# A change to a kernel

A Trainium2 kernel in raw Bass. Each change is traced through the code before it is run; then its result is given, and at the end why.

## The inputs

From the reference program:

~~~python
kernel_name = 'mk_gnn_ffn_d1_gnn_r8_0b0455'
~~~

The reference program's inputs, by name, type and shape:

~~~text
x: float32 [1250, 768]
src: int32 [20000]
dst: int32 [20000]
L0_gnn_W_fc: float32 [64, 64]
L0_gnn_attn_l: float32 [12, 64]
L0_gnn_attn_r: float32 [12, 64]
L0_gnn_W_res: float32 [64, 64]
L0_ffn_gate_w: float32 [32, 768]
L0_ffn_W1: float32 [32, 768, 256]
L0_ffn_b1: float32 [32, 256]
L0_ffn_W2: float32 [32, 256, 256]
L0_ffn_b2: float32 [32, 256]
L0_ffn_W3: float32 [32, 256, 256]
L0_ffn_b3: float32 [32, 256]
L0_ffn_Wl: float32 [32, 256, 768]
L0_ffn_bl: float32 [32, 768]
~~~

## The kernel

This version passes the check below. Parts that the changes do not touch are left out, as marked.

~~~python
from contextlib import ExitStack
import concourse.bass as bass
from concourse import mybir
ALU = mybir.AluOpType
ACT = mybir.ActivationFunctionType
AX = mybir.AxisListType
F32 = mybir.dt.float32
BF16 = mybir.dt.bfloat16
F16 = mybir.dt.float16
I32 = mybir.dt.int32
U32 = mybir.dt.uint32
RMAX = bass.bass_isa.ReduceOp.max
P = 128
SLOPE = 0.2
LN_EPS = 1e-5
GSIZE = 2
WIN = 48
CRING = 8
WSTEP = CRING // GSIZE
WRING = 2
SRING = 4
ACAST = 6
BIAS1 = 4
NEG = 4
WSLOTS = 4
MAX_RANGE = 80.0
MAX_COUNT = 256.0
FAR = 8192.0
class Chain:
    def __init__(self, eng, sem):
        self.eng, self.sem, self.n = eng, sem, 0
    def link(self, ins):
        ins.then_inc(self.sem, 1)
        self.n = self.n + 1
        self.eng.wait_ge(self.sem, self.n)
def at_col(a, i):
    return a[:, i:i + 1] if isinstance(i, int) else a[:, bass.ds(i, 1)]
def at_mid(a, i):
    return a[:, i] if isinstance(i, int) else a[:, bass.ds(i, 1)].squeeze(1)
def run(eng, n, body, chain=None, links=0, first=False):
    n0 = chain.n if chain else 0
    if first:
        body(0, False)
    with eng.Fori(int(first), n - 1) as q:
        if chain:
            chain.n = n0 + q * links
        body(q, False)
    if chain:
        chain.n = n0 + (n - 1) * links
    body(n - 1, True)
def gnn_moe_kernel(nc, x, src, dst, W_fc, attn_l, attn_r, W_res, gate_w,
                   W1, b1, W2, b2, W3, b3, Wl, bl, out, h2_dram, y_dram, res_dram):
    N, F = x.shape
    H, D = attn_l.shape
    E = src.shape[0]
    NX, _, HID = W1.shape
    NT = -(-N // P)
    NP = NT * P
    LAST = N - (NT - 1) * P
    C6 = F // P
    HC = HID // P
    ET = E // P
    EREM = E - ET * P
    ETP = 160
    ET1 = ETP - P
    NG = ETP // GSIZE
    CW = NP + WIN
    KW = NT * WIN
    D1 = D + 1
    ITS = [(0, NT // 2), (NT // 2, NT)]
    PART = NT // 2 * P
    MORE = -(-N // WIN)
    OT = 2 * N // P
    assert NT == 10 and F == 768 and H == 12 and D == 64 and NX == 32 and HID == 256
    with ExitStack() as ctx:
        def sb(name, shape, dt=F32):
            return ctx.enter_context(nc.sbuf_tensor(name, shape, dt))
        def sem(name):
            return ctx.enter_context(nc.semaphore(name))
        banks = [ctx.enter_context(nc.psum_tensor(f"bank{i}", [P, 512], F32)) for i in range(6)]
        duo = ctx.enter_context(nc.psum_tensor("duo", [P, 2, 512], F32))
        ft = sb("ft", [P, NT * H * D1])
# ... lines 83 to 85 left out
        agg = sb("agg", [P, NT * H * D1])
# ... lines 87 to 109 left out
        base = c_mem[:, 0:NT * F].rearrange("p (t f) -> p t f", t=NT)
        def bias_bank(t, i):
            return banks[(1 + 2 * (t % 3) + i) % 6][:, 0:F // 2]
        wslot = [w_mem[:, :], cbf_mem[:, 0:16 * HID], xp_mem[:, 0:16 * HID],
                 c_mem[:, NT * F:NT * F + 16 * HID]]
        w1s = [w[:, 0:C6 * HID].rearrange("p (c m) -> p c m", c=C6) for w in wslot]
        w2s = [w[:, 6 * HID:8 * HID].rearrange("p (c m) -> p c m", c=HC) for w in wslot]
        w3s = [w[:, 8 * HID:10 * HID].rearrange("p (c m) -> p c m", c=HC) for w in wslot]
        wls = [w[:, 10 * HID:16 * HID].rearrange("p (c m) -> p c m", c=HC) for w in wslot]
        xg = [ft[:, F * i:F * (i + 1)] for i in range(2)]
        xgT = [ft[:, F * (2 + i):F * (3 + i)].rearrange("p (c n) -> p c n", c=C6) for i in range(2)]
        ys = [ft[:, F * (4 + i):F * (5 + i)] for i in range(2)]
        hid = [[ft[:, F * 6 + HID * (3 * i + k):F * 6 + HID * (3 * i + k + 1)]
                .rearrange("p (c n) -> p c n", c=HC) for i in range(2)] for k in range(3)]
        YR = 4
        ypair = [agg[:, 2 * F * i:2 * F * (i + 1)] for i in range(YR)]
        xres = [[ft[:, F * (4 + 2 * k + i):F * (5 + 2 * k + i)] for i in range(2)] for k in range(2)]
        def carve(mem, at_float, shape, dt=F32, parts=P):
            n = 1
            for d in shape:
                n *= d
            a = mem[0:parts, at_float:at_float + n]
            if dt != F32:
                a = a.bitcast(dt)
            if len(shape) > 1:
                names = "abcd"[:len(shape)]
                a = a.rearrange(f"p ({' '.join(names)}) -> p {' '.join(names)}",
                                **{c: d for c, d in zip(names[:-1], shape)})
            return a
# ... lines 139 to 146 left out
        bdn = carve(agg, o, [2, P])
        bd = carve(agg, o + 2 * P, [2, P])
        at = carve(agg, o + 4 * P, [C6, 2 * H])
        bda = carve(agg, o + 4 * P + C6 * 2 * H, [C6, 2 * H])
        pen2 = carve(xp_mem, CRING * (P + KW) // 2 + 4 * P, [ETP])
        gate_n = carve(w_mem, 0, [F], parts=NX)
        bn = carve(w_mem, F, [3, HID], parts=NX)
        o = 16 * HID
        mk = carve(cbf_mem, o, [NT, 2, NX])
        o += NT * 2 * NX
        lg, ex, rk, gm = [carve(cbf_mem, o + NT * NX * i, [NT, NX]) for i in range(4)]
        sla = carve(xp_mem, 16 * HID, [4, P])
        o = 16 * HID + 4 * P
        msum, macc = [carve(xp_mem, o + NT * NX // 2 * i, [NT * NX // 2])
                      .bitcast(BF16).rearrange("p (t n) -> p t n", t=NT) for i in range(2)]
        slb = carve(ft, 8 * F, [NT, 2, 2, NX])
        rkm = carve(ft, 8 * F + NT * 4 * NX, [NT, NX])
        c_in = cbf_mem[:, 3 * NP:4 * NP].rearrange("p (t n) -> p t n", t=NT)
        c_row, none_row, e_row, p_row = [cbf_mem[:, i * NP:(i + 1) * NP] for i in range(4)]
        p_t = cbf_mem[:, 4 * NP:5 * NP].rearrange("p (t n) -> p t n", t=NT)
        o = 2 * F
        ov_a = carve(agg, 0, [P])
        ov_b = carve(agg, P, [2, OT])
        ov_v = carve(agg, 2 * P, [2, OT])
        ov_f = carve(agg, 3 * P, [OT])
        ov_s, ov_g = [carve(agg, 3 * P + 32 * i, [OT], I32) for i in (1, 2)]
        ov_rank_i, ov_hi_i, ov_lo_i = [carve(agg, 4 * P + 128 + 32 * i, [NT, 2], I32) for i in range(3)]
        ov_hi, ov_lo, ov_ge, ov_base = [carve(agg, 4 * P + 224 + 32 * i, [NT, 2]) for i in range(4)]
        ov_n, ov_first, ov_end = [carve(agg, 7 * P + 32 * i, [NX]) for i in range(3)]
        ov_ni = carve(agg, 7 * P + 96, [NX], I32)
        ov_tab = carve(agg, 8 * P, [OT, NX])
        ov_tab2 = carve(agg, 8 * P + OT * NX, [OT, NX])
        ov_ex = carve(agg, 8 * P + 2 * OT * NX, [OT])
        ov_exi = carve(agg, 8 * P + 2 * OT * NX + 32, [OT], I32)
        ov_m = carve(agg, 8 * P + 2 * OT * NX + 64, [NT, NX])
        iota_o = carve(agg, 8 * P + 2 * OT * NX + 64 + NT * NX, [OT])
        ident = sb("ident", [P, P])
        ones_f = sb("ones_f", [P, P])
        ones_b = sb("ones_b", [P, P], BF16)
        before = sb("before", [P, P], BF16)
# ... lines 187 to 232 left out
        ex1 = sb("ex1", [P, NT])
        pr = sb("pr", [P, 2, NT])
        psum_pr = sb("psum_pr", [P, NT])
        wk = sb("wk", [P, NT, 2])
        rank = sb("rank", [P, NT, 2])
        slot_v = sb("slot_v", [P, 2, NX])
        slot_f = sb("slot_f", [P, NX])
        slot_s = sb("slot_s", [P, NX], I32)
        slot_g = sb("slot_g", [P, NX], I32)
        gi = [sb(f"gi{i}", [P, 1], I32) for i in range(2)]
        so = [sb(f"so{i}", [P, 1], I32) for i in range(2)]
        (const_ready, pool_chain, dve_chain, edges_zeroed, edges_in, gnnw_zeroed, gnnw_in, small_in,
         edges_float, edges_turned, lo_ready, lo_spread, key_ready, oha_ready, ohb_ready, window_done,
         window_added, counts_ready, bd_turned, bd_ready, bda_done, bda_ready, var1_ready, sd1_ready, var2_ready, sd2_ready, h_ready, h_turned, hT_ready,
         ft_done, ft_ready, res_copied, red_ready, allr_ready, fa_ready, e_made, e_ready, a2_turned, a2T_ready,
         small_turned, smallT_ready, a2m_ready, a2_spread, a2b_ready, compared, mask_ready, x_made, hi_ready,
         rest_made, mid_ready, xp_ready, sums_done, t2_ready, sums_added, x1_ready, h2_ready, h2_turned,
         h2T_ready, logits_done, logits_read, ex_in, ex_lg, ex_made, ex_ready, m_ready, rank_done, gm_ready, gm_turned,
         gmT_ready, sl_ready, slots_done, slots_ready, bias_done, base_ready, xg_zeroed, xg_turned, xgT_a,
         xgT_d, l1_done, g1_ready, l2_done, g2_ready, l3_done, z_ready, l4a_done, l4_done, ya_ready,
         yd_ready, gathers_begun, scatters_begun, neg_ready, ft_free, rden_ready, scaled, maxed, maxed_index, counts_added, counts_zeroed, const2_ready, far_ready, far_all_ready, flag1_ready, more_step, flag2_ready, wide_step, attention_done, rank_max_ready, rank_all_ready, flag3_ready, extra_step, ex_in_w, ex_in_x, ex_out,
         sum_ready, out_done) = [sem(n) for n in (
             "const_ready pool_chain dve_chain edges_zeroed edges_in gnnw_zeroed gnnw_in small_in "
             "edges_float edges_turned lo_ready lo_spread key_ready oha_ready ohb_ready window_done "
# ... lines 257 to 260 left out
             "h2T_ready logits_done logits_read ex_in ex_lg ex_made ex_ready m_ready rank_done gm_ready gm_turned "
             "gmT_ready sl_ready slots_done slots_ready bias_done base_ready xg_zeroed xg_turned xgT_a "
             "xgT_d l1_done g1_ready l2_done g2_ready l3_done z_ready l4a_done l4_done ya_ready "
             "yd_ready gathers_begun scatters_begun neg_ready ft_free rden_ready scaled maxed maxed_index counts_added counts_zeroed const2_ready far_ready far_all_ready flag1_ready more_step flag2_ready wide_step attention_done rank_max_ready rank_all_ready flag3_ready extra_step ex_in_w ex_in_x ex_out "
             "sum_ready out_done").split()]
        x_in = [sem(f"x_in{i}") for i in range(2)]
        res_out = [sem(f"res_out{i}") for i in range(2)]
        xr_in = [sem(f"xr_in{i}") for i in range(2)]
        h2_out = [sem(f"h2_out{i}") for i in range(2)]
        w_in = [sem(f"w_in{i}") for i in range(WSLOTS)]
        xg_in = [sem(f"xg_in{i}") for i in range(2)]
        y_out = [sem(f"y_out{i}") for i in range(2)]
        ypair_in = [sem(f"ypair_in{i}") for i in range(YR)]
        MK = 8 + 5 * NG
        WH = 17
        W0, WT = 4, 6 + WH * H
        XS = 58
        X0, XK = XS + 4 * 2 * NT + 5, 20
        block = ctx.enter_context(nc.Block())
        def rows(t):
            return LAST if t == NT - 1 else P
        def chunks(a, c):
            n = a.shape[-1] // P
            return a.rearrange("p (q c) -> p c q", c=n)[:, c, :]
        @block.sync
        def _(sp):
# ... lines 287 to 309 left out
            for t in range(2, NT + 3):
# ... lines 311 to 313 left out
                if t >= 3:
                    u = t - 3
                    sp.wait_ge(res_copied, 3 * (u + 1))
                    sp.dma_start(res_dram[u * P:(u + 1) * P, :], rt[u % 2]).then_inc(res_out[u % 2], 16)
            def load_expert(e, s):
                for tile, w in ((w1s, W1), (w2s, W2), (w3s, W3), (wls, Wl)):
                    w_e = w[e] if isinstance(e, int) else w[bass.ds(e, 1), :, :].squeeze(0)
                    sp.dma_start(tile[s].rearrange("p c m -> p (c m)"),
                                 w_e.rearrange("(p c) m -> p (c m)", p=P)).then_inc(w_in[s], 16)
            sp.wait_ge(smallT_ready, 2)
            load_expert(0, 0)
            for i in range(2):
                sp.wait_ge(res_out[i], 16 * (NT // 2))
            sp.wait_ge(ft_free, 1)
            for t in range(NT + 1):
                if t == 2:
                    sp.wait_ge(attention_done, 1)
                if t >= 2:
                    sp.wait_ge(x1_ready, t - 1)
                if t < NT:
                    sp.dma_start(xres[0][t % 2][0:rows(t), :], x[t * P:t * P + rows(t), :])\
                        .then_inc(xr_in[t % 2], 16)
                    sp.dma_start(xres[1][t % 2], res_dram[t * P:(t + 1) * P, :]).then_inc(xr_in[t % 2], 16)
                if t in (3, 5, 7):
                    load_expert(t // 2, t // 2)
                if t >= 2:
                    sp.wait_ge(h2_ready, t - 1)
                    sp.dma_start(h2_dram[(t - 2) * P:(t - 1) * P, :], xg[t % 2]).then_inc(h2_out[t % 2], 16)
            sp.wait_ge(h2_ready, NT)
            sp.dma_start(h2_dram[(NT - 1) * P:NT * P, :], xg[1]).then_inc(h2_out[1], 16)
            with sp.Fori(1, NX // WSLOTS) as q:
                for s in range(WSLOTS):
                    sp.wait_ge(l4_done, q * WSLOTS + (s + 1 - WSLOTS))
                    load_expert(q * WSLOTS + s, s)
            sp.wait_ge(flag3_ready, 1)
            with sp.If(sp.value_load(flags[0:1, 2:3]) > 0):
                with sp.Fori(0, OT) as j:
                    sp.wait_ge(extra_step, j * XK + (X0 + 1))
                    e = sp.snap(sp.value_load(at_col(ov_exi[0:1, :], j)), min_val=0, max_val=NX - 1)
                    for tile, w in ((w1s, W1), (w2s, W2), (w3s, W3), (wls, Wl)):
# ... lines 354 to 357 left out
            for i in range(2):
                sp.wait_ge(y_out[i], 16 * (NX // 2))
            for t in range(NT + YR - 1):
                if t < NT:
                    if t >= YR:
                        sp.wait_ge(sum_ready, t - YR + 1)
                    sp.dma_start(ypair[t % YR][0:rows(t), :],
                                 y_dram[2 * t * P:2 * (t * P + rows(t)), :]
                                 .rearrange("(p k) f -> p (k f)", k=2)).then_inc(ypair_in[t % YR], 16)
                u = t - (YR - 1)
                if u >= 0:
# ... lines 369 to 372 left out
        def _(pool):
# ... lines 374 to 409 left out
            def parts(h, s):
                pool.wait_ge(xp_ready, h + 1)
                for b in range(2):
                    g.tensor_tensor(x12[:, :, b, :], at_mid(ft4.rearrange("p t h e -> p h t e"), h),
                                    at_mid(e12[:, b].rearrange("p t h -> p h t"), h).unsqueeze(2)
                                    .broadcast_to([P, NT, D1]), ALU.mult).then_inc(x_made, 1)
                pool.wait_ge(hi_ready, h + 1)
                g.tensor_tensor(x12, x12, xp[s][:, :, 0], ALU.subtract).then_inc(rest_made, 1)
                pool.wait_ge(mid_ready, h + 1)
                g.tensor_tensor(xp[s][:, :, 2], x12, xp[s][:, :, 1], ALU.subtract).then_inc(xp_ready, 1)
# ... lines 420 to 429 left out
            pool.sem_inc(ft_free, 1)
            pool.wait_ge(rden_ready, 1)
            with pool.Fori(0, NT) as t:
                g.tensor_tensor(at_mid(base, t).rearrange("p (h e) -> p h e", h=H), at_mid(agg4, t)[:, :, 0:D],
                                at_mid(rden, t).unsqueeze(2).broadcast_to([P, H, D]), ALU.mult)\
                    .then_inc(scaled, 1)
            for i in range(2):
                pool.wait_ge(h2_out[i], 16 * (NT // 2))
            pool.wait_ge(h2_turned, 2 + NT)
            for i in range(2):
                g.memset(xg[i], 0.0).then_inc(xg_zeroed, 1)
            pool.wait_ge(xg_zeroed, 2)
            pool.wait_ge(slots_ready, 1)
            token_bound = pool.to_reg(NP - 1)
            row_bound = pool.to_reg(2 * NP - 1)
            def gather(e, b):
                ch.link(g.tensor_copy(gi[b][:, :], at_col(slot_g, e)))
                pool.sem_inc(gathers_begun, 1)
                g.indirect_dma_start(xg[b], None, h2_dram, bass.IndirectOffsetOnAxis(gi[b][:, 0:1], 0),
                                     bounds_check=token_bound, oob_is_err=False).then_inc(xg_in[b], 16)
            def scatter(e, b):
                ch.link(g.tensor_copy(so[b][:, :], at_col(slot_s, e)))
                pool.wait_ge(ya_ready, e + 1)
                pool.wait_ge(yd_ready, e + 1)
                pool.sem_inc(scatters_begun, 1)
                g.indirect_dma_start(y_dram, bass.IndirectOffsetOnAxis(so[b][:, 0:1], 0), ys[b], None,
                                     bounds_check=row_bound, oob_is_err=False).then_inc(y_out[b], 16)
            gather(0, 0)
            gather(1, 1)
            def pair(q, last):
                for b in range(2):
                    e = q * 2 + b
                    if not last:
                        pool.wait_ge(xg_turned, e + 1)
                        gather(e + 2, b)
                    pool.wait_ge(y_out[b], q * 16)
                    scatter(e, b)
            pool.wait_ge(rank_max_ready, 1)
            g.partition_all_reduce(rank_all[:, :], rank_max[:, :], P, RMAX).then_inc(rank_all_ready, 1)
            run(pool, NX // 2, pair, ch, 4, first=True)
            pool.wait_ge(flag3_ready, 1)
            with pool.If(pool.value_load(flags[0:1, 2:3]) > 0):
                g.iota(iota_o, pattern=[[1, OT]], base=0, channel_multiplier=0,
                       allow_small_or_imprecise_dtypes=True).then_inc(extra_step, 1)
                pool.wait_ge(y_out[0], NX // 2 * 16)
                with pool.Fori(0, OT) as j:
                    pool.wait_ge(extra_step, j * XK + (X0 + 1))
                    g.tensor_copy(gi[0][:, :], at_col(ov_g, j)).then_inc(extra_step, 1)
                    pool.wait_ge(extra_step, j * XK + (X0 + 2))
                    g.tensor_copy(so[0][:, :], at_col(ov_s, j)).then_inc(extra_step, 1)
                    pool.wait_ge(extra_step, j * XK + (X0 + 3))
                    pool.sem_inc(gathers_begun, 1)
                    g.indirect_dma_start(xg[0], None, h2_dram, bass.IndirectOffsetOnAxis(gi[0][:, 0:1], 0),
                                         bounds_check=token_bound, oob_is_err=False).then_inc(ex_in_x, 16)
                    pool.wait_ge(extra_step, j * XK + (X0 + XK - 1))
# ... lines 485 to 490 left out
        def _(dve):
# ... lines 492 to 530 left out
            def one_hot_rows(q, part):
                n = CRING // 2
                r0 = part * n
                dve.wait_ge(window_done, q * WSTEP + (part + 1) * (WSTEP // 2))
                v.tensor_tensor(oha[:, r0:r0 + n, :], iota_p[:, :].unsqueeze(1).broadcast_to([P, n, P]),
                                (jp_h[:, q * CRING + r0:q * CRING + r0 + n] if isinstance(q, int) else
                                 jp_h[:, bass.ds(q * CRING + r0, n)]).unsqueeze(2).broadcast_to([P, n, P]),
                                ALU.is_equal).then_inc(oha_ready, n)
            def one_hot_columns(q, part, i):
                r = part * CRING // 2 + i
                v.tensor_scalar(ohb[:, r, :], iota_k[:, :], at_col(key, q * CRING + r), None,
                                ALU.is_equal).then_inc(ohb_ready, 1)
            def add_window(q, part, i):
                w = part * WSTEP // 2 + i
                gq = q * WSTEP + w
                lo = dve.value_load(at_col(lo_int[0:1, :], gq), min_val=0, max_val=N - 1)
                dve.wait_ge(window_done, gq + (WSTEP + 1))
                dve.wait_ge(window_added, gq + WRING)
                v.tensor_tensor(c32[:, :, bass.ds(lo, WIN)], c32[:, :, bass.ds(lo, WIN)],
                                banks[w % WRING][:, 0:KW].rearrange("p (t n) -> p t n", t=NT), ALU.add)\
                    .then_inc(window_added, 1)
            def windows(q, last):
                for part in range(2):
                    q1, p1 = (q, 1) if part == 0 else (q + 1, 0)
# ... lines 555 to 565 left out
            def norm(t, xin, hout, var_ready, sd_ready, done, meanwhile=None):
                for i in range(2):
                    link(v.bn_stats(bns[:, i, :], xin[:, i * F // 2:(i + 1) * F // 2]))
                dve.wait_ge(done, t)
                link(v.bn_aggr(mv[:, :], bns[:, :, :]))
                v.tensor_scalar(ve[:, :], mv[:, 1:2], LN_EPS, None, ALU.add).then_inc(var_ready, 1)
                if meanwhile:
                    meanwhile()
                dve.wait_ge(sd_ready, t + 1)
                link(v.reciprocal(rstd[:, :], sd[:, :]))
                v.tensor_scalar(hout, xin, mv[:, 0:1], rstd[:, 0:1], ALU.subtract, ALU.mult).then_inc(done, 1)
            def norm1(t, s, q):
                dve.wait_ge(x_in[s], q * 16 + 16)
                dve.wait_ge(h_turned, t + 1)
                norm(t, xt[s], ht[s], var1_ready, sd1_ready, h_ready)
            def copy_sums(t):
                s = t % 2
                if t >= 2:
                    dve.wait_ge(res_out[s], t // 2 * 16)
                dve.wait_ge(ft_done, t * 2 + 2)
                v.tensor_copy(rt[s][:, 0:512], banks[4][:, :]).then_inc(res_copied, 1)
                v.tensor_copy(rt[s][:, 512:F], banks[5][:, 0:F - 512]).then_inc(res_copied, 1)
                v.tensor_copy(a12[:, t], banks[5][:, 256:256 + 2 * H]).then_inc(res_copied, 1)
# ... lines 589 to 593 left out
            QT = ETP // CRING // NT
# ... lines 595 to 687 left out
            def add_sum(h, s, t):
                r = (s * NT + t) % SRING
                dve.wait_ge(t2_ready, h * NT + (t + 1))
                v.scalar_tensor_tensor(at_mid(agg4[:, t], h), banks[r][:, 0:D1], at_col(f12[:, 0, t, :], h),
                                       t2[:, r, :], ALU.mult, ALU.subtract).then_inc(sums_added, 1)
            def heads(hh, last):
                for s in range(2):
                    h = hh * 2 + s
                    masks(h, 1, lambda t: add_sum(h, s, t))
                    if last and s == 1:
                        for t in range(NT // 2, NT):
                            add_sum(h, s, t)
                    else:
                        masks(h + 1, 0, lambda t: add_sum(h, s, NT // 2 + t))
# ... lines 702 to 753 left out
            def x1_norm(t, s, q):
                bt = at_mid(base, t)
                dve.wait_ge(xr_in[s], q * 32 + 32)
                dve.wait_ge(scaled, t + 1)
                link(v.tensor_tensor(bt, bt, xres[1][s], ALU.add))
                v.scalar_tensor_tensor(bt, bt, 0.0, xres[0][s], ALU.max, ALU.add).then_inc(x1_ready, 1)
                dve.wait_ge(x1_ready, t + 1)
                dve.wait_ge(h2_turned, t + 1)
                dve.wait_ge(h2_out[s], q * 16)
                norm(t, bt, xg[s], var2_ready, sd2_ready, h2_ready,
                     (lambda: largest(t - 2)) if t >= 2 else None)
            def largest(t):
                dve.wait_ge(logits_read, t + 1)
                v.max(mx8[:, t, :], lg[:, t, :]).then_inc(maxed, 1)
                dve.wait_ge(maxed, t + 1)
                v.max_index(ix8[:, t, :], mx8[:, t, :], lg[:, t, :]).then_inc(maxed_index, 1)
# ... lines 770 to 794 left out
            for k in range(2):
# ... lines 796 to 799 left out
                link(v.tensor_tensor(slb[:, :, k, 1, :], mk[:, :, k, :],
                                     wk[:, :, k:k + 1].broadcast_to([P, NT, NX]), ALU.mult))
            v.tensor_tensor(gm[:, :, :], slb[:, :, 0, 1, :], slb[:, :, 1, 1, :], ALU.add).then_inc(gm_ready, 1)
            dve.wait_ge(rank_done, 2)
            link(v.tensor_copy(n_all[:, :], banks[4][:, 0:NX]))
# ... lines 805 to 824 left out
            def add_biases(ts):
                for t in ts:
                    dve.wait_ge(bias_done, t + 1)
                    for i in range(2):
                        v.tensor_tensor(base[:, t, i * F // 2:(i + 1) * F // 2],
                                        base[:, t, i * F // 2:(i + 1) * F // 2], bias_bank(t, i), ALU.add)\
                            .then_inc(base_ready, 1)
            add_biases(range(BIAS1))
            def turn(e, b):
                dve.wait_ge(xg_turned, e + 1)
                v.tensor_copy(xgT[b][:, 3:6, :], duo[:, 1, 0:3 * P].rearrange("p (c n) -> p c n", c=3))\
                    .then_inc(xgT_d, 1)
            def group(q, last):
                for s in range(WSLOTS):
                    e, b = q * WSLOTS + s, s % 2
                    if not (last and s == WSLOTS - 1):
                        turn(e + 1, 1 - b)
                    for m in range(HC):
                        dve.wait_ge(l3_done, e * 2 + (m + 1))
                        v.tensor_scalar(hid[2][b][:, m, :], banks[2 + m][:, 0:P], at_col(bT[:, 2, m, :], e),
                                        None, ALU.add).then_inc(z_ready, 1)
                    dve.wait_ge(l4_done, e + 1)
                    dve.wait_ge(y_out[b], q * 32 + 16 * (s // 2))
                    v.tensor_scalar(ys[b][:, F // 2:F], banks[5][:, 0:F // 2], at_col(slot_v[:, 1, :], e),
                                    None, ALU.mult).then_inc(yd_ready, 1)
# ... lines 850 to 853 left out
                def then(ins):
                    ins.then_inc(extra_step, 1)
                    step[0] += 1
                    dve.wait_ge(extra_step, step[0])
# ... lines 858 to 924 left out
            for t in range(NT):
                dve.wait_ge(ypair_in[t % YR], 16 * (t // YR + 1))
                for k in range(2):
                    ins = v.tensor_tensor(base[0:rows(t), t, :], base[0:rows(t), t, :],
# ... lines 929 to 934 left out
        def _(act):
            a = nc.scalar
            def deviation(t, var_ready, sd_ready):
                act.wait_ge(var_ready, t + 1)
                a.activation(sd[:, :], ve[:, :], ACT.Sqrt).then_inc(sd_ready, 1)
            deviation(0, var1_ready, sd1_ready)
            def tiles1(q, last):
                for s in range(2):
                    t = q * 2 + s
# ... lines 944 to 974 left out
            def pick(h):
                act.wait_ge(a2_spread, h)
                a.activation(a2m[:, :], a2T[:, :], ACT.Copy, scale=at_col(ident[0:H, :], h)).then_inc(a2m_ready, 1)
            def spread0(h):
                act.wait_ge(a2_spread, h + 1)
                act.wait_ge(compared, h * (2 * NT) + NT)
                a.activation(a2b[:, 0:512], banks[4][:, :], ACT.Copy).then_inc(a2b_ready, 1)
                a.activation(a2b[:, 512:PART], duo[:, 0, 0:PART - 512], ACT.Copy).then_inc(a2b_ready, 1)
            def spread1(h):
                act.wait_ge(compared, h * (2 * NT) + 2 * NT)
                a.activation(a2b[:, PART:1024], duo[:, 0, PART - 512:512], ACT.Copy).then_inc(a2b_ready, 1)
                a.activation(a2b[:, 1024:NP], duo[:, 1, 0:NP - 1024], ACT.Copy).then_inc(a2b_ready, 1)
            def high(h, s):
                act.wait_ge(x_made, h * 2 + 2)
                act.wait_ge(sums_done, h * NT)
                a.activation(xp[s][:, :, 0], x12, ACT.Copy).then_inc(hi_ready, 1)
            def middle(h, s):
                act.wait_ge(rest_made, h + 1)
                a.activation(xp[s][:, :, 1], x12, ACT.Copy).then_inc(mid_ready, 1)
            def second_sums(h, s, ts):
                for t in ts:
                    r = (s * NT + t) % SRING
                    act.wait_ge(sums_done, h * NT + (t + 1 + NT))
                    a.activation(t2[:, r, :], banks[r][:, D1:2 * D1], ACT.Copy,
                                 scale=at_col(f12[:, 1, t, :], h)).then_inc(t2_ready, 1)
            def heads(hh, last):
                for s in range(2):
                    h = hh * 2 + s
# ... lines 1003 to 1035 left out
            deviation(0, var2_ready, sd2_ready)
            def tiles2(q, last):
                for s in range(2):
                    t = q * 2 + s
                    if not (last and s == 1):
                        deviation(t + 1, var2_ready, sd2_ready)
                    act.wait_ge(h2_turned, t + 3)
                    for i in range(2):
                        a.activation(xgT[s][:, 3 * i:3 * i + 3, :],
                                     duo[:, i, 0:3 * P].rearrange("p (c n) -> p c n", c=3), ACT.Copy)\
                            .then_inc(h2T_ready, 1)
                    act.wait_ge(logits_done, t + 1)
                    a.activation(at_mid(lg, t), banks[4 + s][:, 0:NX], ACT.Copy).then_inc(logits_read, 1)
# ... lines 1049 to 1056 left out
            for i in range(3):
                n = min(512, NP - 512 * i)
                a.activation(gmT[:, 512 * i:512 * i + n], banks[1 + i][0:NX, 0:n], ACT.Copy).then_inc(gmT_ready, 1)
            def turn(e, b):
                act.wait_ge(xg_turned, e + 1)
                a.activation(xgT[b][:, 0:3, :], duo[:, 0, 0:3 * P].rearrange("p (c n) -> p c n", c=3), ACT.Copy)\
                    .then_inc(xgT_a, 1)
            def gelu1(e, b):
                for m in range(HC):
                    act.wait_ge(l1_done, e * 2 + (m + 1))
                    a.activation(hid[0][b][:, m, :], banks[m][:, 0:P], ACT.Gelu,
                                 bias=at_col(bT[:, 0, m, :], e)).then_inc(g1_ready, 1)
            def group(q, last):
                for s in range(WSLOTS):
                    e, b = q * WSLOTS + s, s % 2
                    more = not (last and s == WSLOTS - 1)
                    if more:
                        turn(e + 1, 1 - b)
                    for m in range(HC):
                        act.wait_ge(l2_done, e * 2 + (m + 1))
                        a.activation(hid[1][b][:, m, :], banks[2 + m][:, 0:P], ACT.Gelu,
                                     bias=at_col(bT[:, 1, m, :], e)).then_inc(g2_ready, 1)
                    if more:
                        gelu1(e + 1, 1 - b)
                    act.wait_ge(l4a_done, e + 1)
                    act.wait_ge(y_out[b], q * 32 + 16 * (s // 2))
                    a.activation(ys[b][:, 0:F // 2], banks[4][:, 0:F // 2], ACT.Copy,
                                 scale=at_col(slot_v[:, 1, :], e)).then_inc(ya_ready, 1)
# ... lines 1085 to 1099 left out
        def _(pe):
            T = nc.tensor
# ... lines 1102 to 1113 left out
            pe.wait_ge(lo_ready, 1)
            T.matmul(banks[2][:, 0:NG], ones_f[0:1, :], lo_min[0:1, :], start=True, stop=True).then_inc(lo_spread, 1)
            for k in range(2):
                ins = T.transpose(banks[3][:, k * P:(k + 1) * P], bdn[:, k, :], ident[:, :])
            ins.then_inc(bd_turned, 1)
            T.matmul(banks[4][:, 0:C6 * 2 * H], bdn[:, 0, :], at[:, :, :].rearrange("p c n -> p (c n)"),
                     start=True, stop=True).then_inc(bda_done, 1)
            pe.wait_ge(key_ready, 1)
            pe.wait_ge(bd_ready, 1)
            def windows(q, part):
                for w in range(part * WSTEP // 2, (part + 1) * WSTEP // 2):
                    pe.wait_ge(window_added, q * WSTEP + (w + 1))
                    for k in range(GSIZE):
                        r = w * GSIZE + k
                        pe.wait_ge(oha_ready, q * CRING + (r + 1))
                        pe.wait_ge(ohb_ready, q * CRING + (r + 1))
                        ins = T.matmul(banks[w % WRING][:, 0:KW], oha[:, r, :], ohb[:, r, :],
                                       start=(k == 0), stop=(k == GSIZE - 1))
                    ins.then_inc(window_done, 1)
            pe.wait_ge(bda_ready, 1)
            def transposes(tile, done):
                for c in range(C6):
                    ins = T.transpose(duo[:, c // 3, P * (c % 3):P * (c % 3) + P],
                                      tile(c), ident[:, :])
                ins.then_inc(done, 1)
            def tiles1(q, last):
                for s in range(2):
                    t = q * 2 + s
# ... lines 1142 to 1188 left out
            def spread(h):
                pe.wait_ge(a2m_ready, h + 1)
                pe.wait_ge(a2b_ready, h * 4)
                T.matmul(banks[4][:, :], ones_f[0:H, :], a2m[:, 0:512], start=True, stop=True)
                T.matmul(duo[:, 0, :], ones_f[0:H, :], a2m[:, 512:1024], start=True, stop=True)
                T.matmul(duo[:, 1, 0:NP - 1024], ones_f[0:H, :], a2m[:, 1024:NP], start=True, stop=True)\
                    .then_inc(a2_spread, 1)
            def heads(hh, last):
                for s in range(2):
                    h = hh * 2 + s
# ... lines 1199 to 1226 left out
            with pe.Else():
# ... lines 1228 to 1231 left out
                with pe.Fori(0, NT) as t:
# ... lines 1233 to 1238 left out
                    with pe.Fori(0, H) as h:
# ... lines 1240 to 1255 left out
                        ins.then_inc(wide_step, 1)
            def tiles2(q, last):
                for s in range(2):
                    t = q * 2 + s
                    pe.wait_ge(h2_ready, t + 1)
                    pe.wait_ge(h2T_ready, t * 2)
                    transposes(lambda c: chunks(xg[s], c), h2_turned)
                    pe.wait_ge(h2T_ready, t * 2 + 2)
                    pe.wait_ge(logits_read, q * 2)
                    for c in range(C6):
                        ins = T.matmul(banks[4 + s][:, 0:NX], xgT[s][:, c, :], gateT[:, c, :],
                                       start=(c == 0), stop=(c == C6 - 1))
                    ins.then_inc(logits_done, 1)
# ... lines 1269 to 1272 left out
            T.matmul(banks[0][:, 0:NT * NX], ones_b[:, :], macc[:, :, :].rearrange("p t n -> p (t n)"),
                     start=False, stop=True).then_inc(rank_done, 1)
            for k, chosen in enumerate((macc, msum)):
                ins = T.matmul(banks[4][:, 0:NX], ones_b[:, :], chosen[:, NT - 1, :], start=(k == 0), stop=(k == 1))
# ... lines 1277 to 1281 left out
            for n in range(2 * NT):
                pe.wait_ge(sl_ready, n + 1)
                T.matmul(banks[0][:, 0:2 * NX], sla[:, n % 4, :],
                         slb[:, n // 2, n % 2].rearrange("p k n -> p (k n)"),
                         start=(n == 0), stop=(n == 2 * NT - 1)).then_inc(slots_done, 1)
            pe.wait_ge(gmT_ready, 3)
            pe.wait_ge(slots_ready, 1)
            def biases(ts):
                for t in ts:
                    if t >= 3:
                        pe.wait_ge(base_ready, 2 * (t - 2))
                    for i in range(2):
                        ins = T.matmul(bias_bank(t, i), gmT[:, t * P:(t + 1) * P],
                                       bln[:, i * F // 2:(i + 1) * F // 2], start=True, stop=True)
                    ins.then_inc(bias_done, 1)
            biases(range(BIAS1))
            pe.wait_ge(base_ready, 2 * BIAS1)
            def turn(e, b, q, half):
                pe.wait_ge(xg_in[b], q * 32 + 16 * (half + 1))
                pe.wait_ge(xgT_a, e)
                pe.wait_ge(xgT_d, e)
                transposes(lambda c: chunks(xg[b], c), xg_turned)
            def layer1(e, s, b, m, q):
                if m == 0:
                    pe.wait_ge(w_in[s], q * 64 + 64)
                    pe.wait_ge(xgT_a, e + 1)
                    pe.wait_ge(xgT_d, e + 1)
                pe.wait_ge(g1_ready, e * 2 + (m - 1) if not isinstance(e, int) or e > 0 else 0)
                for c in range(C6):
                    ins = T.matmul(banks[m][:, 0:P], chunks(w1s[s][:, c, :], m), xgT[b][:, c, :],
                                   start=(c == 0), stop=(c == C6 - 1))
                ins.then_inc(l1_done, 1)
            def layer(w, xin, done):
                for m in range(HC):
                    for c in range(HC):
                        ins = T.matmul(banks[2 + m][:, 0:P], chunks(w[:, c, :], m), xin[:, c, :],
                                       start=(c == 0), stop=(c == HC - 1))
                    ins.then_inc(done, 1)
            def group(q, last):
                for s in range(WSLOTS):
                    e, b = q * WSLOTS + s, s % 2
                    more = not (last and s == WSLOTS - 1)
                    q1, s1 = (q, s + 1) if s < WSLOTS - 1 else (q + 1, 0)
                    if more:
                        turn(e + 1, 1 - b, q1, s1 // 2)
                    pe.wait_ge(g1_ready, e * 2 + 2)
                    pe.wait_ge(z_ready, e * 2)
                    layer(w2s[s], hid[0][b], l2_done)
                    if more:
                        layer1(e + 1, s1, 1 - b, 0, q1)
                    pe.wait_ge(g2_ready, e * 2 + 2)
                    layer(w3s[s], hid[1][b], l3_done)
                    if more:
                        layer1(e + 1, s1, 1 - b, 1, q1)
                    pe.wait_ge(z_ready, e * 2 + 2)
                    pe.wait_ge(ya_ready, e)
                    pe.wait_ge(yd_ready, e)
                    for i, done in enumerate((l4a_done, l4_done)):
                        for c in range(HC):
                            ins = T.matmul(banks[4 + i][:, 0:F // 2], hid[2][b][:, c, :],
                                           wls[s][:, c, i * F // 2:(i + 1) * F // 2],
                                           start=(c == 0), stop=(c == HC - 1))
                        ins.then_inc(done, 1)
            turn(0, 0, 0, 0)
            for m in range(HC):
                layer1(0, 0, 0, m, 0)
            run(pe, NX // WSLOTS, group, first=True)
            pe.wait_ge(flag3_ready, 1)
            with pe.If(pe.value_load(flags[0:1, 2:3]) > 0):
                for i in range(2 * NT):
                    pe.wait_ge(extra_step, XS + 4 * i + 3)
                    T.matmul(banks[0][:, 0:2 * OT], ov_a, ov_b.rearrange("p k n -> p (k n)"),
                             start=(i == 0), stop=(i == 2 * NT - 1)).then_inc(extra_step, 1)
                with pe.Fori(0, OT) as j:
                    n = j * XK + (X0 + 1)
                    pe.wait_ge(extra_step, n + 2)
                    pe.wait_ge(ex_in_x, j * 16 + 16)
                    transposes(lambda c: chunks(xg[0], c), extra_step)
                    pe.wait_ge(extra_step, n + 5)
                    pe.wait_ge(ex_in_w, j * 64 + 64)
# ... lines 1362 to 1385 left out
_INS = ['x', 'src', 'dst', 'L0_gnn_W_fc', 'L0_gnn_attn_l', 'L0_gnn_attn_r', 'L0_gnn_W_res', 'L0_ffn_gate_w',
        'L0_ffn_W1', 'L0_ffn_b1', 'L0_ffn_W2', 'L0_ffn_b2', 'L0_ffn_W3', 'L0_ffn_b3', 'L0_ffn_Wl', 'L0_ffn_bl']
_DEBUG = False
def kernel(**inputs):
# ... lines 1390 to 1395 left out
    for name in _INS:
        a = _np.ascontiguousarray(inputs[name])
        arrays[f"in_{name}"] = a
        args.append(nc.dram_tensor(f"in_{name}", a.shape, _mybir.dt.from_np(a.dtype), kind="ExternalInput").ap())
    n, f = inputs['x'].shape
    padded = -(-n // 128) * 128
    out = nc.dram_tensor("out", (n, f), _mybir.dt.float32, kind="ExternalOutput").ap()
    kind = "ExternalOutput" if _DEBUG else "Internal"
    h2 = nc.dram_tensor("h2", (padded, f), _mybir.dt.float32, kind=kind).ap()
    y = nc.dram_tensor("y", (2 * padded, f), _mybir.dt.float32, kind=kind).ap()
    res = nc.dram_tensor("res", (padded, f), _mybir.dt.float32, kind=kind).ap()
# ... lines 1407 to 1410 left out
~~~

## The check

Each version is built for the chip and then run in the instruction-level simulator with its race detector on. The run must end, and the outputs must be finite and agree with the reference within bounds. A version can fail by a data race, a semaphore race, a deadlock, NaN or inf, wrong values, a read of memory that it has not written, or a refusal by the build. The simulator fills memory that was never written with NaN and refuses most reads of bytes that still belong to an earlier tile.

## Change 1, to the kernel above

~~~diff
--- before.py
+++ after.py
@@ -20,7 +20,7 @@
 WRING = 2
 SRING = 4
 ACAST = 6
-BIAS1 = 4
+BIAS1 = 6
 NEG = 4
 WSLOTS = 4
 MAX_RANGE = 80.0
@@ -116,7 +116,7 @@
         w2s = [w[:, 6 * HID:8 * HID].rearrange("p (c m) -> p c m", c=HC) for w in wslot]
         w3s = [w[:, 8 * HID:10 * HID].rearrange("p (c m) -> p c m", c=HC) for w in wslot]
         wls = [w[:, 10 * HID:16 * HID].rearrange("p (c m) -> p c m", c=HC) for w in wslot]
-        xg = [ft[:, F * i:F * (i + 1)] for i in range(2)]
+        xg = [ft[:, F * i:F * (i + 1)] for i in (0, 1, 8, 9)]
         xgT = [ft[:, F * (2 + i):F * (3 + i)].rearrange("p (c n) -> p c n", c=C6) for i in range(2)]
         ys = [ft[:, F * (4 + i):F * (5 + i)] for i in range(2)]
         hid = [[ft[:, F * 6 + HID * (3 * i + k):F * 6 + HID * (3 * i + k + 1)]
@@ -159,12 +159,11 @@
         o = 16 * HID + 4 * P
         msum, macc = [carve(xp_mem, o + NT * NX // 2 * i, [NT * NX // 2])
                       .bitcast(BF16).rearrange("p (t n) -> p t n", t=NT) for i in range(2)]
-        slb = carve(ft, 8 * F, [NT, 2, 2, NX])
-        rkm = carve(ft, 8 * F + NT * 4 * NX, [NT, NX])
+        slb = carve(agg, YR * 2 * F, [NT, 2, 2, NX])
+        rkm = carve(agg, YR * 2 * F + NT * 4 * NX, [NT, NX])
         c_in = cbf_mem[:, 3 * NP:4 * NP].rearrange("p (t n) -> p t n", t=NT)
         c_row, none_row, e_row, p_row = [cbf_mem[:, i * NP:(i + 1) * NP] for i in range(4)]
         p_t = cbf_mem[:, 4 * NP:5 * NP].rearrange("p (t n) -> p t n", t=NT)
-        o = 2 * F
         ov_a = carve(agg, 0, [P])
         ov_b = carve(agg, P, [2, OT])
         ov_v = carve(agg, 2 * P, [2, OT])
@@ -239,7 +238,7 @@
         slot_f = sb("slot_f", [P, NX])
         slot_s = sb("slot_s", [P, NX], I32)
         slot_g = sb("slot_g", [P, NX], I32)
-        gi = [sb(f"gi{i}", [P, 1], I32) for i in range(2)]
+        gi = [sb(f"gi{i}", [P, 1], I32) for i in range(WSLOTS)]
         so = [sb(f"so{i}", [P, 1], I32) for i in range(2)]
         (const_ready, pool_chain, dve_chain, edges_zeroed, edges_in, gnnw_zeroed, gnnw_in, small_in,
          edges_float, edges_turned, lo_ready, lo_spread, key_ready, oha_ready, ohb_ready, window_done,
@@ -268,7 +267,7 @@
         xr_in = [sem(f"xr_in{i}") for i in range(2)]
         h2_out = [sem(f"h2_out{i}") for i in range(2)]
         w_in = [sem(f"w_in{i}") for i in range(WSLOTS)]
-        xg_in = [sem(f"xg_in{i}") for i in range(2)]
+        xg_in = [sem(f"xg_in{i}") for i in range(WSLOTS)]
         y_out = [sem(f"y_out{i}") for i in range(2)]
         ypair_in = [sem(f"ypair_in{i}") for i in range(YR)]
         MK = 8 + 5 * NG
@@ -334,13 +333,13 @@
                     sp.dma_start(xres[0][t % 2][0:rows(t), :], x[t * P:t * P + rows(t), :])\
                         .then_inc(xr_in[t % 2], 16)
                     sp.dma_start(xres[1][t % 2], res_dram[t * P:(t + 1) * P, :]).then_inc(xr_in[t % 2], 16)
-                if t in (3, 5, 7):
-                    load_expert(t // 2, t // 2)
                 if t >= 2:
                     sp.wait_ge(h2_ready, t - 1)
                     sp.dma_start(h2_dram[(t - 2) * P:(t - 1) * P, :], xg[t % 2]).then_inc(h2_out[t % 2], 16)
             sp.wait_ge(h2_ready, NT)
             sp.dma_start(h2_dram[(NT - 1) * P:NT * P, :], xg[1]).then_inc(h2_out[1], 16)
+            for s in range(1, WSLOTS):
+                load_expert(s, s)
             with sp.Fori(1, NX // WSLOTS) as q:
                 for s in range(WSLOTS):
                     sp.wait_ge(l4_done, q * WSLOTS + (s + 1 - WSLOTS))
@@ -436,9 +435,9 @@
             for i in range(2):
                 pool.wait_ge(h2_out[i], 16 * (NT // 2))
             pool.wait_ge(h2_turned, 2 + NT)
-            for i in range(2):
+            for i in range(WSLOTS):
                 g.memset(xg[i], 0.0).then_inc(xg_zeroed, 1)
-            pool.wait_ge(xg_zeroed, 2)
+            pool.wait_ge(xg_zeroed, WSLOTS)
             pool.wait_ge(slots_ready, 1)
             token_bound = pool.to_reg(NP - 1)
             row_bound = pool.to_reg(2 * NP - 1)
@@ -454,19 +453,19 @@
                 pool.sem_inc(scatters_begun, 1)
                 g.indirect_dma_start(y_dram, bass.IndirectOffsetOnAxis(so[b][:, 0:1], 0), ys[b], None,
                                      bounds_check=row_bound, oob_is_err=False).then_inc(y_out[b], 16)
-            gather(0, 0)
-            gather(1, 1)
-            def pair(q, last):
-                for b in range(2):
-                    e = q * 2 + b
+            for s in range(WSLOTS):
+                gather(s, s)
+            def group(q, last):
+                for s in range(WSLOTS):
+                    e = q * WSLOTS + s
                     if not last:
                         pool.wait_ge(xg_turned, e + 1)
-                        gather(e + 2, b)
-                    pool.wait_ge(y_out[b], q * 16)
-                    scatter(e, b)
+                        gather(e + WSLOTS, s)
+                    pool.wait_ge(y_out[s % 2], q * 32 + 16 * (s // 2))
+                    scatter(e, s % 2)
             pool.wait_ge(rank_max_ready, 1)
             g.partition_all_reduce(rank_all[:, :], rank_max[:, :], P, RMAX).then_inc(rank_all_ready, 1)
-            run(pool, NX // 2, pair, ch, 4, first=True)
+            run(pool, NX // WSLOTS, group, ch, 2 * WSLOTS, first=True)
             pool.wait_ge(flag3_ready, 1)
             with pool.If(pool.value_load(flags[0:1, 2:3]) > 0):
                 g.iota(iota_o, pattern=[[1, OT]], base=0, channel_multiplier=0,
@@ -1296,11 +1295,11 @@
                     ins.then_inc(bias_done, 1)
             biases(range(BIAS1))
             pe.wait_ge(base_ready, 2 * BIAS1)
-            def turn(e, b, q, half):
-                pe.wait_ge(xg_in[b], q * 32 + 16 * (half + 1))
+            def turn(e, q, s):
+                pe.wait_ge(xg_in[s], q * 16 + 16)
                 pe.wait_ge(xgT_a, e)
                 pe.wait_ge(xgT_d, e)
-                transposes(lambda c: chunks(xg[b], c), xg_turned)
+                transposes(lambda c: chunks(xg[s], c), xg_turned)
             def layer1(e, s, b, m, q):
                 if m == 0:
                     pe.wait_ge(w_in[s], q * 64 + 64)
@@ -1323,7 +1322,7 @@
                     more = not (last and s == WSLOTS - 1)
                     q1, s1 = (q, s + 1) if s < WSLOTS - 1 else (q + 1, 0)
                     if more:
-                        turn(e + 1, 1 - b, q1, s1 // 2)
+                        turn(e + 1, q1, s1)
                     pe.wait_ge(g1_ready, e * 2 + 2)
                     pe.wait_ge(z_ready, e * 2)
                     layer(w2s[s], hid[0][b], l2_done)
@@ -1342,7 +1341,7 @@
                                            wls[s][:, c, i * F // 2:(i + 1) * F // 2],
                                            start=(c == 0), stop=(c == HC - 1))
                         ins.then_inc(done, 1)
-            turn(0, 0, 0, 0)
+            turn(0, 0, 0)
             for m in range(HC):
                 layer1(0, 0, 0, m, 0)
             run(pe, NX // WSLOTS, group, first=True)
~~~

### Trace

1. Hunks, in order.
 - `BIAS1` 4 → 6: the bias matmuls and adds before the experts cover six tiles.
 - `xg` gains two views, ft 8F and 9F.
 - `slb`, `rkm` move from ft 8F to agg `YR * 2 * F`; `o = 2 * F` goes.
 - `gi` and `xg_in` become four each.
 - The loads of experts 1 to 3 move behind the last h2 store on the sync queue.
 - The pool engine zeroes four `xg`, waits `xg_zeroed` 4, issues four gathers, then runs groups of four with `2 * WSLOTS` links.
 - The tensor engine's `turn` takes (e, q, s) and waits `xg_in[s]`; its three call sites follow.

2. Bounds. ft and agg hold 10*12*65 = 7800 floats each. `xg[2]` is 6144..6912 and `xg[3]` 6912..7680. `slb` is 6144 + 10*2*2*32 = 7424, and `rkm` ends at 7424 + 320 = 7744. All fit.

3. Neighbours in ft during the experts: `xgT` 1536..3072, `ys` 3072..4608, `hid` from 4608 to 4608 + 6*256 = 6144, `xres` 3072..6144. Nothing printed reaches 6144 except the new `xg`. Neighbours in agg: `ypair` is four times 1536 and ends at exactly 6144. The overflow tables start at 0; with OT at most 20 `iota_o` ends near 1024 + 1280 + 64 + 320 + 20 = 2708. Neither touches `slb` or `rkm`, even if the overflow path rereads them.

4. Does agg still hold attention sums when `slb` or `rkm` is written? The floats from 6144 belong to tiles 7 to 9 of agg4. Their printed reader is the pool's multiply, `.then_inc(scaled, 1)`. The vector engine runs `dve.wait_ge(scaled, t + 1)` in `x1_norm` for every t, so by t = 9 it has seen 10. The masks and weights that `slb` is made from need all ten tiles of logits, which follow those norms. `link(v.tensor_tensor(slb[:, :, k, 1, :], ...` therefore comes after the last agg read. The lines that write `rkm` and the other half of `slb` are left out; both depend on the routing result as well.

5. Is ft 8F free when the pool zeroes it? The memsets come after `pool.wait_ge(h2_turned, 2 + NT)` and both `h2_out` at 80. ft's printed attention readers are the pool's own multiplies into `x12`, whose results pass through `xp`, the sums and `scaled` before any h2 tile exists. `slb` no longer lives there, so the tensor engine's slot matmuls, which may run beside the memset, read agg instead. Moving `slb` is what makes this memset safe. The wide path's lines are left out, but the tensor engine's transposes counted by `h2_turned` follow them in its program.

6. Who writes `xg[2]` and `xg[3]` first? `g.memset(xg[i], 0.0)` for i in 0..3, four increments, then `pool.wait_ge(xg_zeroed, WSLOTS)`. Rows that the bounds check skips thus hold 0, then finite rows of an earlier expert. No NaN enters the transposes by this route.

7. The gather counts. Experts 0..3 fill slots 0..3; each `xg_in[s]` goes to 16. Group q = 0, s = 0: the wait is xg_turned 1, then expert 4 goes to slot 0, raising `xg_in[0]` to 32. The tensor engine's `turn(4, 1, 0)` waits 1*16 + 16 = 32. At q = 3, s = 2 the caller passes e + 1 = 15, q1 = 3, s1 = 3 and waits `xg_in[3]` 64: experts 3, 7, 11 and 15 give four gathers. Last: expert 31, q = 7, s = 3 waits 128, eight gathers. At s = 3 of a group `q1, s1` is (q + 1, 0), which agrees.

8. Can a gather overwrite a tile still being transposed, or an index still being read? `pool.wait_ge(xg_turned, e + 1)` precedes `gather(e + WSLOTS, s)`. That count comes from the last transpose of expert e, which itself waited for the full `xg_in[s]`. So the DMA has landed, `gi[s]` is spent and the tile is read. The DMA page of the Trainium skill asks for one semaphore per in-flight slot, as the early engines' increments of a later DMA can fill the count that is waited for; here each slot has its own semaphore and one gather at a time.

9. The scatter side. Old wait: y_out[b] at (e // 2) * 16. New: q*32 + 16*(s // 2), the same number: e = 6 gives 32 + 16 = 48 against 3*16. `so[b]` and the previous scatter are thus closed by the line `pool.wait_ge(y_out[s % 2], ...)`. Vector and scalar engines use the same formula for `ys`.

10. The chain. A full group links four gather copies and four scatter copies, 8, which is `2 * WSLOTS`. `run` takes n0 after the four opening gathers; body(0) ends at n0 + 8, trip q starts at n0 + 8q, the last body at n0 + 56. `Fori(1, 7)` reaches e + 4 = 31 at most, inside `slot_g`.

11. Deadlock? The pool's scatter(e) waits `ya_ready` and `yd_ready` e + 1. For those the tensor engine needs `turn(e + 1)`, whose gather was issued three experts earlier. The gather of e + 4 waits for xg_turned e + 1, and stands behind scatter(e - 1) in the pool's order. The cycle is looser than before. The overflow gather uses `xg[0]` and `gi[0]`, whose last expert is 28; the pool has by then waited for `ya_ready` 32.

12. Moved weight loads. They follow `sp.wait_ge(h2_ready, NT)`, which never depends on experts 1 to 3. Each still adds 64 to `w_in[s]`, and `layer1` of expert s waits 64. Slots end at float 4096 of cbf_mem and xp_mem, while `mk` starts at 4096 and `sla` at 4096; the later time meets no new tenant there. The reload at q = 1 waits `l4_done` s + 1, unaltered.

13. Biases. Banks by tile: t = 0 uses 1, 2; t = 1 uses 3, 4; t = 2 uses 5, 0; then it repeats. t = 3 waits base_ready 2, t = 4 waits 4, t = 5 waits 6: in each case the adds of tile t - 3 are done before its banks are rewritten. The vector engine makes 12 increments, and `pe.wait_ge(base_ready, 2 * BIAS1)` asks 12 before expert 0 uses the banks. The second batch is left out; if it starts at BIAS1, tile 6 waits 8 and tile 9 waits 14, both reachable. Its guard for banks 4 and 5 is unseen, but the old batch opened at t = 4 on banks 3 and 4.

14. The dropped `o = 2 * F` has no printed use afterwards; lines 187 to 232 are partly unseen. The added tiles are [P, 1], and the added semaphores are two.

15. Weighing: every count traced agrees. The riskiest new access is the write of `slb` over agg's attention sums, closed by `dve.wait_ge(scaled, t + 1)`; next is the reuse of `xg[s]`, closed by `pool.wait_ge(xg_turned, e + 1)`. What remains is unseen code naming `xg_in`, `BIAS1` or `o`. The forecast is a pass.

Verdict before the run: it passes the check (chance of passing: 86 in 100).

### Result

The version passed the check.

## Why change 1 passed

A near version failed with a data race:

~~~text
RaceCondition: Single-core race (core 0)
WRITE(ft) without proper synchronization with prior op WRITE(ft) which is Pool instruction #87, but this WRITE is only synchronized with Pool instructions through #84.
Prior Instruction I-510 :  PL Memset out=[dt.float32@ft_set+6144:[[7800, 128], [1, 768]]] mode=Const constant=0  update:S[xg_zeroed]++1
Current Instruction I-3830 : DVE TensorTensor wait:S[dve_chain]>=133 out=[dt.float32@ft_set+6144:[[7800, 128], [128, 10], [1, 32]]] in=[dt.float32@cbf_mem_set+4096:[[6400, 128], [64, 10], [1, 32]], dt.float32@pair_id_set:[[20, 128], [2, 10], [0, 32]]] op=AluOpType.mult  update:S[dve_chain]++1
~~~

From that version to this one:

~~~diff
--- before.py
+++ after.py
@@ -160,10 +160,9 @@
         msum, macc = [carve(xp_mem, o + NT * NX // 2 * i, [NT * NX // 2])
                       .bitcast(BF16).rearrange("p (t n) -> p t n", t=NT) for i in range(2)]
-        slb = carve(ft, 8 * F, [NT, 2, 2, NX])
-        rkm = carve(ft, 8 * F + NT * 4 * NX, [NT, NX])
+        slb = carve(agg, YR * 2 * F, [NT, 2, 2, NX])
+        rkm = carve(agg, YR * 2 * F + NT * 4 * NX, [NT, NX])
         c_in = cbf_mem[:, 3 * NP:4 * NP].rearrange("p (t n) -> p t n", t=NT)
         c_row, none_row, e_row, p_row = [cbf_mem[:, i * NP:(i + 1) * NP] for i in range(4)]
         p_t = cbf_mem[:, 4 * NP:5 * NP].rearrange("p (t n) -> p t n", t=NT)
-        o = 2 * F
         ov_a = carve(agg, 0, [P])
         ov_b = carve(agg, P, [2, OT])
~~~

The easiest place to break is ft from float 6144. The change puts `xg[2]` there through `for i in (0, 1, 8, 9)`, and the pool engine zeroes it with `g.memset(xg[i], 0.0).then_inc(xg_zeroed, 1)` once the h2 tiles are turned and stored. At that time the vector engine may still be building the routing products in `slb`, with lines such as `link(v.tensor_tensor(slb[:, :, k, 1, :], mk[:, :, k, :],`. Neither engine's printed waits order one against the other.

The line that keeps it right is `slb = carve(agg, YR * 2 * F, [NT, 2, 2, NX])`, with `rkm` behind it: both leave ft for agg 6144 to 7744, above `ypair`, which ends at 6144. There `dve.wait_ge(scaled, t + 1)` in `x1_norm` has put every pool read of the attention sums before the vector engine's write.

The near version kept `slb = carve(ft, 8 * F, [NT, 2, 2, NX])`. Its message names such a pair: the pool Memset I-510 on `ft_set+6144`, 768 wide, updating `xg_zeroed`, and the vector TensorTensor I-3830 writing `ft_set+6144` in ten rows of 32 with step 128, the shape of one `slb` plane. Its operands, cbf_mem at 4096 (`mk`) and `pair_id`, fit a product made from the routing masks. The write starts at 6144, so it is the plane `slb[:, :, 0, 0, :]`, whose line is left out; the printed plane, `slb[:, :, 0, 1, :]`, starts 32 floats later. The rule, two unordered writes to the same bytes, comes from the message.

On a chip. No chip run of this version is shown, and a pass in the simulator leaves that open.

The trace in hindsight. The forecast was right. Step 5 decided it: "Moving `slb` is what makes this memset safe", with step 4 closing the new place in agg through `scaled`. Step 5 looked at the tensor engine's reads of `slb`; the message shows the vector engine's write as the other side, cured by the same move. One detail of step 1 is false: the tensor engine's `turn` has two call sites in the diff, `turn(e + 1, q1, s1)` and `turn(0, 0, 0)`, not three; nothing in the forecast rested on it. Steps 4 and 5 rested partly on left-out lines, as they said: the writes of `rkm`, the other half of `slb`, and the wide path. Steps 13 and 14 left open the second bias batch and any use of `o`; the pass settles both for the simulator, for this input. The overflow and wide paths may not have run at all, so they stay open.

To carry over. When a ring of buffers grows into space that held a short-lived tile, check that every writer and reader of that tile is ordered with the new buffer's first write, or that the tile moved to a place whose last reader is awaited.
